# Retuned attention inner loop: shorter rounds, paired wide score matmuls, one stacked-query tile, prefetched input blocks, and row-maxima split moved to other engines

A Trainium2 kernel in Tile, reviewed for correctness before it was run.

## The reference

~~~python
import numpy as np
import jax
import jax.numpy as jnp
def _softmax(x, axis=-1):
    return jax.nn.softmax(x, axis=axis)
def _gelu(x):
    return jax.nn.gelu(x, approximate=True)
def _silu(x):
    return jax.nn.silu(x)
def _sigmoid(x):
    return jax.nn.sigmoid(x)
def _layernorm(x, axis=-1, eps=1e-05):
    m = jnp.mean(x, axis=axis, keepdims=True)
    v = jnp.var(x, axis=axis, keepdims=True)
    return (x - m) / jnp.sqrt(v + eps)
def _scatter_add(tgt, idx, src, axis=0):
    return tgt.at[idx].add(src)
def _segment_sum(src, seg, n):
    return jax.ops.segment_sum(src, seg, n)
kernel_name = 'mk_seq_preln_d1_jaxref_r4_3aadac'
def setup_inputs(seed: int=0):
    np.random.seed(seed)
    _w = jnp.asarray
    def _L0_attn_setup():
        import jax, jax.numpy as jnp
        import numpy as np
        B, S, D = (4, 256, 512)
        H, G = (16, 2)
        HD = D // H
        def rotate_half(x):
            x1, x2 = (x[..., :x.shape[-1] // 2], x[..., x.shape[-1] // 2:])
            return jnp.concatenate([-x2, x1], axis=-1)
        key = jax.random.key(seed)
        ks = jax.random.split(key, 9)
        scale = 0.02
        return {'x': jax.random.normal(ks[0], (B, S, D), jnp.float32), 'wq': jax.random.normal(ks[1], (D, D), jnp.float32) * scale, 'bq': jnp.zeros((D,), jnp.float32), 'wk': jax.random.normal(ks[2], (D, G * HD), jnp.float32) * scale, 'bk': jnp.zeros((G * HD,), jnp.float32), 'wv': jax.random.normal(ks[3], (D, G * HD), jnp.float32) * scale, 'bv': jnp.zeros((G * HD,), jnp.float32), 'wo': jax.random.normal(ks[4], (D, D), jnp.float32) * scale, 'bo': jnp.zeros((D,), jnp.float32)}
    _L0_attn_in = _L0_attn_setup()
    def _L0_ffn_setup():
        import jax, jax.numpy as jnp
        import numpy as np
        E4M3_MAX = 448.0
        def _quant_e4m3(t):
            amax = jnp.max(jnp.abs(t)).astype(jnp.float32)
            scale = jnp.maximum(amax / E4M3_MAX, 1e-12)
            fp8 = (t.astype(jnp.float32) / scale).astype(jnp.float8_e4m3fn)
            return (fp8, scale)
        def _scaled_mm(a_fp8, b_fp8, sa, sb):
            acc = jnp.matmul(a_fp8.astype(jnp.float32), b_fp8.astype(jnp.float32))
            return (acc * (sa * sb)).astype(jnp.bfloat16)
        key = jax.random.key(seed)
        k1, k2 = jax.random.split(key)
        x = jax.random.normal(k1, (4, 512, 512), dtype=jnp.bfloat16)
        weight = (jax.random.normal(k2, (512, 512), dtype=jnp.bfloat16) * 0.02).astype(jnp.bfloat16)
        return {'x': x, 'weight': weight}
    _L0_ffn_in = _L0_ffn_setup()
    _d = {'L0_attn_x': _L0_attn_in['x'], 'L0_attn_wq': _L0_attn_in['wq'], 'L0_attn_bq': _L0_attn_in['bq'], 'L0_attn_wk': _L0_attn_in['wk'], 'L0_attn_bk': _L0_attn_in['bk'], 'L0_attn_wv': _L0_attn_in['wv'], 'L0_attn_bv': _L0_attn_in['bv'], 'L0_attn_wo': _L0_attn_in['wo'], 'L0_attn_bo': _L0_attn_in['bo'], 'L0_ffn_weight': _L0_ffn_in['weight']}
    _x0 = _d['L0_attn_x']
    _d['L0_attn_x'] = jax.random.normal(jax.random.fold_in(jax.random.key(seed), 1), (2, 2048, 512), dtype=_x0.dtype)
    del _x0
    return _d
def reference(L0_attn_x, L0_attn_wq, L0_attn_bq, L0_attn_wk, L0_attn_bk, L0_attn_wv, L0_attn_bv, L0_attn_wo, L0_attn_bo, L0_ffn_weight):
    def _L0_attn_ref(x, wq, bq, wk, bk, wv, bv, wo, bo):
        import jax, jax.numpy as jnp
        import numpy as np
        B, S, D = (4, 256, 512)
        H, G = (16, 2)
        HD = D // H
        def rotate_half(x):
            x1, x2 = (x[..., :x.shape[-1] // 2], x[..., x.shape[-1] // 2:])
            return jnp.concatenate([-x2, x1], axis=-1)
        b, s, d = x.shape
        hd = HD
        q = (x @ wq + bq).reshape(b, s, H, hd)
        k = (x @ wk + bk).reshape(b, s, G, hd)
        v = (x @ wv + bv).reshape(b, s, G, hd)
        inv_freq = 1.0 / 2500 ** (jnp.arange(0, hd, 2, dtype=jnp.float32) / hd)
        t = jnp.arange(s, dtype=jnp.float32)
        freqs = jnp.outer(t, inv_freq)
        freqs = jnp.concatenate([freqs, freqs], -1)
        sin = jnp.sin(freqs)[:, None, :]
        cos = jnp.cos(freqs)[:, None, :]
        q = q * cos + rotate_half(q) * sin
        q = q * hd ** (-0.5)
        k = k * cos + rotate_half(k) * sin
        reps = H // G
        k_exp = jnp.repeat(k, reps, axis=2)
        v_exp = jnp.repeat(v, reps, axis=2)
        scores = jnp.einsum('bqhd,bkhd->bhqk', q, k_exp) * hd ** (-0.5)
        attn = jax.nn.softmax(scores, axis=-1)
        out = jnp.einsum('bhqk,bkhd->bqhd', attn, v_exp).reshape(b, s, d)
        return out @ wo + bo
    def _L0_ffn_ref(x, weight):
        import jax, jax.numpy as jnp
        import numpy as np
        E4M3_MAX = 448.0
        def _quant_e4m3(t):
            amax = jnp.max(jnp.abs(t)).astype(jnp.float32)
            scale = jnp.maximum(amax / E4M3_MAX, 1e-12)
            fp8 = (t.astype(jnp.float32) / scale).astype(jnp.float8_e4m3fn)
            return (fp8, scale)
        def _scaled_mm(a_fp8, b_fp8, sa, sb):
            acc = jnp.matmul(a_fp8.astype(jnp.float32), b_fp8.astype(jnp.float32))
            return (acc * (sa * sb)).astype(jnp.bfloat16)
        w_fp8, w_scale = _quant_e4m3(weight)
        x2d = x.reshape(-1, x.shape[-1])
        x_fp8, x_scale = _quant_e4m3(x2d)
        out2d = _scaled_mm(x_fp8, w_fp8.T, x_scale, w_scale)
        return out2d.reshape(*x.shape[:-1], out2d.shape[-1])
    x = L0_attn_x
    x = x + _L0_attn_ref(_layernorm(x, axis=-1), L0_attn_wq, L0_attn_bq, L0_attn_wk, L0_attn_bk, L0_attn_wv, L0_attn_bv, L0_attn_wo, L0_attn_bo)
    x = x + _L0_ffn_ref(_layernorm(x, axis=-1), L0_ffn_weight)
    return x
_drawn_inputs = setup_inputs
def setup_inputs(seed=0):
    import zlib
    import numpy as np
    out = dict(_drawn_inputs(seed))
    spreads = {'L0_attn_bq': (0.0, 0.8),
     'L0_attn_bk': (0.0, 0.8),
     'L0_attn_bv': (0.0, 0.1),
     'L0_attn_bo': (0.0, 0.1)}
    factors = {'L0_attn_wq': 8.0, 'L0_attn_wk': 8.0, 'L0_attn_wv': 8.0}
    for name, (base, spread) in spreads.items():
        noise = np.random.default_rng([zlib.crc32(name.encode()), seed]).standard_normal(out[name].shape)
        drawn = base * np.exp(spread * noise) if base else spread * noise
        out[name] = jnp.asarray(drawn.astype(out[name].dtype))
    for name, factor in factors.items():
        out[name] = (out[name] * factor).astype(out[name].dtype)
    return out
~~~

## The kernel before

This version passed the check below.

~~~python
from contextlib import ExitStack
import concourse.bass as bass
import concourse.tile as tile
from concourse import bass_isa, mybir
from concourse._compat import with_exitstack
from concourse.masks import make_identity
F32 = mybir.dt.float32
F32R = mybir.dt.float32r
BF16 = mybir.dt.bfloat16
U32 = mybir.dt.uint32
AF = mybir.ActivationFunctionType
ALU = mybir.AluOpType
AX = mybir.AxisListType
P = 128
HEADS = 16
GROUPS = 2
HD = 32
TB = 512
NT = TB // P
EPS = 1e-5
E4M3_MAX = 448.0
@with_exitstack
def preln_attn_fp8_ffn_kernel(
    ctx: ExitStack,
    tc: tile.TileContext,
    x: bass.AP,
    wq: bass.AP,
    bq: bass.AP,
    wk: bass.AP,
    bk: bass.AP,
    wv: bass.AP,
    bv: bass.AP,
    wo: bass.AP,
    bo: bass.AP,
    w_ffn: bass.AP,
    cos_t: bass.AP,
    sin_t: bass.AP,
    rot_t: bass.AP,
    out: bass.AP,
):
    nc = tc.nc
    B, S, D = x.shape
    NB = S // TB
    NTS = S // P
    NKB = S // TB
    DC = D // P
    NBLK = B * NB
    QUADS = HEADS // 4
    KD = GROUPS * HD
    SCALE = 1.0 / HD
    HB = 256
    HT = HB // P
    HALVES = TB // HB
    ROUND = 4
    ROUNDS = NTS // ROUND
    LEAD = 3
    const = ctx.enter_context(tc.tile_pool(name="const", bufs=1))
    xpool = ctx.enter_context(tc.tile_pool(name="x", bufs=2))
    keys = ctx.enter_context(tc.tile_pool(name="keys", bufs=1))
    wide = ctx.enter_context(tc.tile_pool(name="wide", bufs=1))
    ppool = ctx.enter_context(tc.tile_pool(name="p", bufs=8))
    papool = ctx.enter_context(tc.tile_pool(name="pa", bufs=3))
    w2 = ctx.enter_context(tc.tile_pool(name="w2", bufs=6))
    cs = ctx.enter_context(tc.tile_pool(name="cs", bufs=1))
    small = ctx.enter_context(tc.tile_pool(name="small", bufs=4))
    dram = ctx.enter_context(tc.tile_pool(name="dram", bufs=1, space=bass.MemoryType.DRAM))
    ps_t = ctx.enter_context(tc.tile_pool(name="ps_t", bufs=1, space=bass.MemoryType.PSUM))
    ps_s = ctx.enter_context(tc.tile_pool(name="ps_s", bufs=2, space=bass.MemoryType.PSUM))
    ps_av = ctx.enter_context(tc.tile_pool(name="ps_av", bufs=1, space=bass.MemoryType.PSUM))
    ps_work = ctx.enter_context(tc.tile_pool(name="ps_work", bufs=1, space=bass.MemoryType.PSUM))
    def t2(name, dtype=F32):
        return w2.tile([P, TB], dtype, tag="w2", name=name)
    spread = [0]
    def bank(name, dtype=F32):
        shape = [P, TB * 4 // mybir.dt.size(dtype)] if dtype != F32 else [P, TB]
        if attending[0]:
            return ps_work.tile(shape, dtype, tag="work", name=name)
        spread[0] += 1
        kind = spread[0] % 4
        if kind < 2:
            return ps_t.tile([P, TB], F32, tag="EO"[kind], name=name)
        if kind == 2:
            return ps_work.tile([P, TB], F32, tag="work", name=name)
        return ps_av.tile([P, TB], F32, tag="av", name=name)
    attending = [False]
    x_in = x.rearrange("b (n t p) d -> (b n) p t d", t=NT, p=P)
    y_out = out.rearrange("b (n t p) d -> (b n) p t d", t=NT, p=P)
    def load_x(n, name):
        t = xpool.tile([P, NT, D], F32, tag="x", name=f"x_{name}_{n}")
        nc.sync.dma_start(t, x_in[n])
        return t
    x0 = load_x(0, "kv")
    wk_sb = const.tile([P, DC, KD], F32, tag="wk", name="wk_sb")
    nc.scalar.dma_start(wk_sb, wk.rearrange("(c p) n -> p c n", p=P))
    wv_sb = const.tile([P, DC, KD], F32, tag="wv", name="wv_sb")
    nc.scalar.dma_start(wv_sb, wv.rearrange("(c p) n -> p c n", p=P))
    rot_sb = const.tile([P, P], F32, tag="rot", name="rot_sb")
    nc.scalar.dma_start(rot_sb, rot_t)
    wq_sb = const.tile([P, DC, D], F32, tag="wq", name="wq_sb")
    nc.scalar.dma_start(wq_sb, wq.rearrange("(c p) n -> p c n", p=P))
    bq_sb = const.tile([P, DC], F32, tag="bq", name="bq_sb")
    bk_sb = const.tile([KD, 1], F32, tag="bk", name="bk_sb")
    with nc.allow_non_contiguous_dma(reason="biases onto partitions"):
        nc.scalar.dma_start(bq_sb, bq.rearrange("(c p) -> p c", p=P))
        nc.scalar.dma_start(bk_sb, bk.rearrange("(p o) -> p o", o=1))
    bv_sb = const.tile([P, KD], F32, tag="bv", name="bv_sb")
    nc.scalar.dma_start(bv_sb, bv.partition_broadcast(P))
    wo_sb = const.tile([P, DC, D], F32, tag="wo", name="wo_sb")
    nc.scalar.dma_start(wo_sb, wo.rearrange("(c p) n -> p c n", p=P))
    bo_sb = const.tile([P, D], F32, tag="bo", name="bo_sb")
    nc.scalar.dma_start(bo_sb, bo.partition_broadcast(P))
    ident = const.tile([P, P], F32, tag="ident", name="ident")
    make_identity(nc, ident)
    ident_bf = const.tile([P, P], BF16, tag="ident_bf", name="ident_bf")
    nc.vector.tensor_copy(ident_bf, ident)
    neg_half = const.tile([P, NT], F32, tag="neg_half", name="neg_half")
    nc.gpsimd.memset(neg_half, -0.5)
    ones = const.tile([P, HD], F32, tag="ones", name="ones")
    nc.gpsimd.memset(ones, 1.0)
    sel = const.tile([P, 4, P], F32R, tag="sel", name="sel")
    nc.gpsimd.memset(sel.bitcast(F32), 0.0)
    for j in range(4):
        nc.gpsimd.memset(sel[j * HD : j * HD + 2, j, :].bitcast(F32), -1.0)
    mrow = const.tile([P, HB], F32R, tag="mrow", name="mrow")
    nc.gpsimd.memset(mrow.bitcast(F32), 0.0)
    def layernorm_stats(src, mean, rstd, name):
        stats = small.tile([P, NT, 6], F32, tag="stats", name=f"stats_{name}")
        mv = small.tile([P, NT, 2], F32, tag="mv", name=f"mv_{name}")
        for i in range(NT):
            nc.vector.bn_stats(stats[:, i, :], src[:, i, :])
            nc.vector.bn_aggr(mv[:, i, :], stats[:, i, :])
            if i % 2:
                yield
        var = small.tile([P, NT], F32, tag="var", name=f"var_{name}")
        nc.vector.tensor_scalar(var, mv[:, :, 1], EPS, None, ALU.add)
        nc.vector.tensor_copy(mean, mv[:, :, 0])
        nc.gpsimd.tensor_tensor(rstd, var, neg_half, ALU.pow)
    def quantized_scale(amax, scale, inv):
        whole = small.tile([P, 1], F32, tag="whole", name="whole")
        nc.gpsimd.partition_all_reduce(whole, amax, P, bass_isa.ReduceOp.max)
        nc.vector.tensor_scalar(scale, whole, 1.0 / E4M3_MAX, 1e-12, ALU.mult, ALU.max)
        nc.vector.reciprocal(inv, scale)
    def round_e4m3(dst, v, magic):
        nc.vector.tensor_scalar(
            magic.bitcast(U32), v.bitcast(U32), 0x7F800000, None, ALU.bitwise_and
        )
        nc.vector.tensor_scalar(magic, magic, 2.0**-6, 1.5 * 2.0**20, ALU.max, ALU.mult)
        nc.gpsimd.tensor_tensor(v, v, magic, ALU.add)
        nc.vector.tensor_tensor(dst, v, magic, ALU.subtract)
    def halves(src, rows, name):
        hi = t2(f"hi_{name}", F32R)
        lo = t2(f"lo_{name}", F32R)
        nc.scalar.copy(hi[:rows], src)
        nc.gpsimd.tensor_tensor(lo[:rows], src, hi[:rows].bitcast(F32), ALU.subtract)
        return hi, lo
    mean1 = const.tile([P, NBLK, NT], F32, tag="mean1", name="mean1")
    rstd1 = const.tile([P, NBLK, NT], F32, tag="rstd1", name="rstd1")
    def load_tables(n):
        blk = n % NB
        csb = cs.tile([P, 2, TB], F32, tag="cs", name=f"cs_{n}")
        nc.sync.dma_start(csb[:, 0, :], cos_t[:, blk * TB : (blk + 1) * TB])
        nc.sync.dma_start(csb[:, 1, :], sin_t[:, blk * TB : (blk + 1) * TB])
        return csb
    def normalized(n, xt, xnT, name):
        def normalize(i):
            xn = t2(f"xn_{name}_{i}")
            nc.vector.tensor_scalar(
                xn,
                xt[:, i, :],
                mean1[:, n, i : i + 1],
                rstd1[:, n, i : i + 1],
                ALU.subtract,
                ALU.mult,
            )
            return xn
        xn = normalize(0)
        yield
        for i in range(NT):
            ahead = normalize(i + 1) if i + 1 < NT else None
            tp = bank(f"tp_{name}_{i}")
            for c in range(DC):
                nc.tensor.transpose(tp[:, c * P : (c + 1) * P], xn[:, c * P : (c + 1) * P], ident)
            nc.scalar.copy(
                xnT[:, :, i * P : (i + 1) * P], tp.rearrange("p (c t) -> p c t", c=DC)
            )
            xn = ahead
            yield
    def product(dst, lhs, rhs):
        for c in range(DC):
            nc.tensor.matmul(dst, lhs(c), rhs(c), start=(c == 0), stop=(c == DC - 1))
            if c < DC - 1:
                yield
    def rope(dst, src, bias, rows, csb, name):
        q = t2(f"q_{name}")
        nc.scalar.activation(q[:rows], src[:rows], AF.Identity, bias=bias)
        yield
        r = bank(f"r_{name}")
        nc.tensor.matmul(r[:rows], rot_sb[:rows, :rows], q[:rows], start=True, stop=True)
        u = t2(f"u_{name}")
        nc.vector.tensor_tensor(u[:rows], r[:rows], csb[:rows, 1, :], ALU.mult)
        nc.gpsimd.tensor_tensor(q[:rows], q[:rows], csb[:rows, 0, :], ALU.mult)
        nc.gpsimd.tensor_tensor(dst, u[:rows], q[:rows], ALU.add)
        yield
    kS, dkS, kS_far, dkS_far, vX = {}, {}, {}, {}, {}
    kx = const.tile([KD, HB + TB], F32, tag="kx", name="kx")
    def key_tile(what, b, g):
        return keys.tile([P, S], F32R, tag=f"{what}{g}", name=f"{what}_{b}_{g}")
    for g in range(GROUPS):
        kS[0, g] = key_tile("kS", 0, g)
        dkS[0, g] = key_tile("dkS", 0, g)
        for b in range(1, B):
            for what, far in (("kS", kS_far), ("dkS", dkS_far)):
                far[b, g] = dram.tile(
                    [P, S], F32, tag=f"{what}_far_{b}_{g}", name=f"{what}_far_{b}_{g}"
                )
    def fetch_keys(what, b, g):
        near, far = (kS, kS_far) if what == "kS" else (dkS, dkS_far)
        near[b, g] = key_tile(what, b, g)
        nc.sync.dma_start(near[b, g].bitcast(F32), far[b, g])
    def project_kv(n, xt=None):
        b, blk = divmod(n, NB)
        if xt is None:
            xt = load_x(n, "kv")
            yield
            yield
        csb = load_tables(n)
        yield from layernorm_stats(xt, mean1[:, n, :], rstd1[:, n, :], f"1_{n}")
        yield
        xnT = wide.tile([P, DC, TB], F32, tag="xnT", name=f"xnT_kv_{n}")
        yield from normalized(n, xt, xnT, f"kv_{n}")
        if b not in vX:
            vX[b] = wide.tile([P, NTS, GROUPS, HD], F32, tag="vX", name=f"vX_{b}", bufs=2)
        pk = bank(f"pk_{n}")
        yield from product(pk[:KD], lambda c: wk_sb[:, c, :], lambda c: xnT[:, c, :])
        if blk == 0:
            nc.gpsimd.memset(kx[:, :HB], 0.0)
        else:
            nc.gpsimd.tensor_copy(kx[:, :HB], kx[:, TB:])
        yield from rope(kx[:, HB:], pk, bk_sb, KD, csb, f"k_{n}")
        for i in range(NT):
            pv = bank(f"pv_{n}_{i}")
            for c in range(DC):
                nc.tensor.matmul(
                    pv[:, :KD],
                    xnT[:, c, i * P : (i + 1) * P],
                    wv_sb[:, c, :],
                    start=(c == 0),
                    stop=(c == DC - 1),
                )
            nc.vector.tensor_tensor(
                vX[b][:, blk * NT + i, :, :],
                pv[:, :KD].rearrange("p (g d) -> p g d", g=GROUPS),
                bv_sb.rearrange("p (g d) -> p g d", g=GROUPS),
                ALU.add,
            )
            yield
        cols = slice(blk * TB, (blk + 1) * TB)
        for what, near, far in (("k", kS, kS_far), ("dk", dkS, dkS_far)):
            if what == "k":
                src = kx[:, HB:]
            else:
                src = t2(f"dk_{n}")[:KD]
                nc.gpsimd.tensor_tensor(src, kx[:, HB:], kx[:, :TB], ALU.subtract)
            hi, lo = halves(src, KD, f"{what}_{n}")
            for g in range(GROUPS):
                for r in range(4):
                    part = (lo if r >= 2 else hi)[g * HD : (g + 1) * HD, :].bitcast(F32)
                    rows = slice(r * HD, (r + 1) * HD)
                    if b == 0:
                        nc.sync.dma_start(near[b, g][rows, cols].bitcast(F32), part)
                    else:
                        nc.sync.dma_start(far[b, g][rows, cols], part)
            yield
    q_raw = {}
    def project_q(n):
        xt = load_x(n, "q")
        csb = load_tables(n)
        yield
        yield
        xnT = wide.tile([P, DC, TB], F32, tag="xnT", name=f"xnT_q_{n}")
        yield from normalized(n, xt, xnT, f"q_{n}")
        q = wide.tile([P, QUADS, TB], F32, tag="q", name=f"q_{n}", bufs=2)
        for m in range(QUADS):
            pq = bank(f"pq_{n}_{m}")
            yield from product(
                pq, lambda c, m=m: wq_sb[:, c, m * P : (m + 1) * P], lambda c: xnT[:, c, :]
            )
            yield from rope(q[:, m, :], pq, bq_sb[:, m : m + 1], P, csb, f"q_{n}_{m}")
        q_raw[n] = q
    quads = [(n, quad) for n in range(NBLK) for quad in range(QUADS)]
    units = [(k, half) for k in range(len(quads)) for half in range(HALVES)]
    qst = {}
    def stack_queries(k):
        n, quad = quads[k]
        hi, lo = halves(q_raw[n][:, quad, :], P, f"q_{n}_{quad}")
        qst[k] = []
        for j in range(4):
            t = wide.tile([P, TB], F32R, tag=f"qst{j}", name=f"qst_{k}_{j}", bufs=2)
            for r in range(4):
                part = (lo if r % 2 else hi)[j * HD : (j + 1) * HD, :].bitcast(F32)
                nc.sync.dma_start(t[r * HD : (r + 1) * HD, :].bitcast(F32), part)
            qst[k].append(t)
    def batch(k):
        return quads[k][0] // NB
    def group(k):
        return quads[k][1] // (QUADS // GROUPS)
    def scores_for_maxima():
        for u, (k, half) in enumerate(units):
            part = small.tile([P, HT, 4, NKB], F32, tag="part", name=f"part_{u}", bufs=3)
            for i in range(HT):
                for kb in range(NKB):
                    for j in range(4):
                        s = ps_s.tile([P, TB], F32, tag="s", name=f"s_{u}_{i}_{kb}_{j}")
                        at = (half * HT + i) * P
                        nc.tensor.matmul(
                            s,
                            qst[k][j][:, at : at + P],
                            kS[batch(k), group(k)][:, kb * TB : (kb + 1) * TB],
                            start=True,
                            stop=True,
                        )
                        nc.vector.tensor_reduce(part[:, i, j, kb : kb + 1], s, AX.X, ALU.max)
                        if j == 1:
                            yield u
                    if (i, kb) == (HT - 1, NKB - 1):
                        mview = mrow.rearrange("p (i j r) -> p i j r", i=HT, j=4)
                        mx = small.tile([P, HT, 4], F32, tag="mx", name=f"mx_{u}")
                        nc.vector.tensor_reduce(mx, part, AX.X, ALU.max)
                        nc.vector.tensor_copy(mview[:, :, :, 0], mx)
                        nc.vector.tensor_tensor(
                            mview[:, :, :, 1], mx, mview[:, :, :, 0].bitcast(F32), ALU.subtract
                        )
                    yield u
    maxima = {}
    def gather_maxima(u):
        tp = ps_s.tile([P, TB], F32, tag="s", name=f"mtp_{u}")
        for i in range(HT):
            nc.tensor.transpose(
                tp[:, i * P : (i + 1) * P], mrow[:, i * P : (i + 1) * P].bitcast(F32), ident
            )
        mT = wide.tile([P, HB], F32R, tag="mT", name=f"mT_{u}")
        nc.scalar.copy(mT, tp[:, :HB])
        maxima[u] = mT
    mean2 = const.tile([P, NBLK, NT], F32, tag="mean2", name="mean2")
    rstd2 = const.tile([P, NBLK, NT], F32, tag="rstd2", name="rstd2")
    amax2 = const.tile([P, NBLK * NT], F32, tag="amax2", name="amax2")
    y_far = [
        dram.tile([P, NT, D], F32, tag=f"y_far_{n}", name=f"y_far_{n}") for n in range(NBLK)
    ]
    def finish_block(n, attn):
        xt = load_x(n, "res")
        for _ in range(2):
            yield
        for i in range(NT):
            nc.gpsimd.tensor_tensor(xt[:, i, :], xt[:, i, :], bo_sb, ALU.add)
            po = bank(f"po_{n}_{i}")
            yield from product(
                po, lambda c, i=i: attn[:, c, i * P : (i + 1) * P], lambda c: wo_sb[:, c, :]
            )
            nc.vector.tensor_tensor(xt[:, i, :], po, xt[:, i, :], ALU.add)
            yield
        nc.sync.dma_start(y_far[n], xt)
        yield from layernorm_stats(xt, mean2[:, n, :], rstd2[:, n, :], f"2_{n}")
        yield
        for i in range(NT):
            t = t2(f"xn2_{n}_{i}")
            nc.vector.tensor_scalar(
                t,
                xt[:, i, :],
                mean2[:, n, i : i + 1],
                rstd2[:, n, i : i + 1],
                ALU.subtract,
                ALU.mult,
            )
            nc.vector.tensor_reduce(
                amax2[:, n * NT + i : n * NT + i + 1], t, AX.X, ALU.max, apply_absolute_value=True
            )
            yield
    w_scale = const.tile([P, 1], F32, tag="w_scale", name="w_scale")
    wT = const.tile([P, DC, D], BF16, tag="wT", name="wT")
    def prepare_weight():
        w_all = xpool.tile([P, DC, D], BF16, tag="x", name="w_ffn")
        w = [w_all[:, o, :] for o in range(DC)]
        wmax = small.tile([P, DC], F32, tag="wmax", name="wmax")
        nc.sync.dma_start(w_all, w_ffn.rearrange("(c p) k -> p c k", p=P))
        yield
        yield
        for o in range(DC):
            nc.vector.tensor_reduce(
                wmax[:, o : o + 1], w[o], AX.X, ALU.max, apply_absolute_value=True
            )
            yield
        wmax1 = small.tile([P, 1], F32, tag="wmax1", name="wmax1")
        nc.vector.tensor_reduce(wmax1, wmax, AX.X, ALU.max)
        inv = const.tile([P, 1], F32, tag="winv", name="winv")
        quantized_scale(wmax1, w_scale, inv)
        yield
        for o in range(DC):
            v = t2(f"w_scaled_{o}")
            nc.vector.tensor_scalar(v, w[o], inv, None, ALU.mult)
            magic = t2(f"w_magic_{o}")
            round_e4m3(w[o], v, magic)
            yield
            yield
            tp = ps_work.tile([P, DC, P], BF16, tag="work", name=f"wtp_{o}")
            for c in range(DC):
                nc.tensor.transpose(tp[:, c, :], w[o][:, c * P : (c + 1) * P], ident_bf)
            nc.scalar.copy(wT[:, :, o * P : (o + 1) * P], tp)
            yield
    def run(steps):
        for _ in steps:
            pass
    run(project_kv(0, x0))
    run(project_q(0))
    stack_queries(0)
    for n in range(1, NB):
        run(project_kv(n))
    stack_queries(1)
    scores = scores_for_maxima()
    for _ in range(HT * NKB * 2):
        next(scores)
    gather_maxima(0)
    attending[0] = True
    queue = []
    attn_of = {}
    def work():
        while queue:
            try:
                next(queue[0])
                return
            except StopIteration:
                queue.pop(0)
    def enqueue(u):
        k, half = units[u]
        n, quad = quads[k]
        if half == 0 and quad == 0:
            if n + 1 < NBLK:
                queue.append(project_q(n + 1))
            if NB + n < NBLK:
                queue.append(project_kv(NB + n))
            if n == NB:
                queue.append(prepare_weight())
        if half == 0:
            if k + 1 < len(quads) and k + 1 not in qst:
                while quads[k + 1][0] not in q_raw:
                    work()
                stack_queries(k + 1)
            b = batch(k)
            if b + 1 < B and n == (b + 1) * NB - 1:
                if quad == 2:
                    fetch_keys("kS", b + 1, 0)
                    fetch_keys("dkS", b + 1, 0)
            if b > 0 and n == b * NB and quad == 0:
                fetch_keys("kS", b, 1)
                fetch_keys("dkS", b, 1)
    finishing = []
    def finish_heads(u, avs):
        k, half = units[u]
        n, quad = quads[k]
        both = w2.tile([P, 2, HB], F32, tag="w2", name=f"both_{u}")
        nc.scalar.copy(both, avs)
        yield
        for c in range(HB // P):
            piece = both[:, 1, c * P : (c + 1) * P]
            nc.vector.reciprocal(piece, piece)
            yield
        nc.gpsimd.tensor_tensor(
            attn_of[n][:, quad, half * HB : (half + 1) * HB], both[:, 0, :], both[:, 1, :], ALU.mult
        )
        if quad == QUADS - 1 and half == HALVES - 1:
            queue.append(finish_block(n, attn_of.pop(n)))
    def step_finishing():
        for f in list(finishing):
            if next(f, "end") == "end":
                finishing.remove(f)
    def columns(u, chunks, probs, pairs, avs):
        k, half = units[u]
        for kc, p in zip(chunks, probs):
            for j in range(4):
                nc.tensor.matmul(
                    avs[j * HD : (j + 1) * HD, 0, :],
                    vX[batch(k)][:, kc, group(k), :],
                    p[:, j, :],
                    start=(kc == 0),
                    stop=(kc == NTS - 1),
                    tile_position=(0, j * HD),
                    skip_group_check=True,
                )
        for i, pa in enumerate(pairs):
            for j in range(4):
                nc.tensor.matmul(
                    avs[j * HD : (j + 1) * HD, 1, :],
                    ones,
                    pa[:, j, :],
                    start=False,
                    stop=(chunks[-1] == NTS - 1 and i == len(pairs) - 1),
                    tile_position=(0, j * HD),
                    skip_group_check=True,
                )
    def add_pair(u, kc, a, b):
        pa = papool.tile([P, 4, HB], F32, tag="pa", name=f"pa_{u}_{kc}")
        nc.gpsimd.tensor_tensor(pa, a, b, ALU.add)
        return pa
    def close_round(before):
        u, r, chunks, probs, pairs = before
        if r == 0:
            avs_of[u] = ps_av.tile([P, 2, HB], F32, tag="av", name=f"avs_{u}")
        columns(u, chunks, probs, pairs, avs_of[u])
        if r == ROUNDS - 1:
            f = finish_heads(u, avs_of.pop(u))
            next(f)
            finishing.append(f)
    avs_of = {}
    before = None
    with tc.manual_schedule():
        for _ in range(LEAD):
            next(scores)
        for u, (k, half) in enumerate(units):
            n, quad = quads[k]
            if half == 0 and quad == 0:
                attn_of[n] = wide.tile(
                    [P, QUADS, TB], F32, tag="attn", name=f"attn_{n}", bufs=2
                )
            enqueue(u)
            banks = [
                ps_t.tile([P, 4, HB], F32, tag="EO"[parity], name=f"T_{u}_{parity}")
                for parity in range(2)
            ]
            for r in range(ROUNDS):
                chunks = list(range(r * ROUND, (r + 1) * ROUND))
                probs, pairs = [], []
                for slot, kc in enumerate(chunks):
                    T = banks[kc % 2]
                    if kc < 2:
                        for j in range(4):
                            nc.tensor.matmul(
                                T[:, j, :],
                                sel[:, j, :],
                                maxima[u],
                                start=(j % 2 == 0),
                                stop=True,
                                skip_group_check=True,
                            )
                    for j in range(4):
                        nc.tensor.matmul(
                            T[:, j, :],
                            dkS[batch(k), group(k)][:, kc * P : (kc + 1) * P],
                            qst[k][j][:, half * HB : (half + 1) * HB],
                            start=False,
                            stop=True,
                            skip_group_check=True,
                        )
                    p = ppool.tile([P, 4, HB], F32, tag="p", name=f"p_{u}_{kc}")
                    nc.scalar.activation(p, T, AF.Exp, scale=SCALE)
                    probs.append(p)
                    next(scores, None)
                    step_finishing()
                    if slot == 1:
                        pairs.append(add_pair(u, kc, *probs[:2]))
                    if slot in (1, 2) or (slot == 3 and n < NB):
                        work()
                    if r == ROUNDS - 1 and slot == 3 and u + 1 < len(units):
                        gather_maxima(u + 1)
                if before is not None:
                    close_round(before)
                pairs.append(add_pair(u, kc, *probs[2:]))
                before = (u, r, chunks, probs, pairs)
        close_round(before)
        while finishing:
            step_finishing()
        while queue:
            work()
    xmax = small.tile([P, 1], F32, tag="xmax", name="xmax")
    nc.vector.tensor_reduce(xmax, amax2, AX.X, ALU.max)
    x_scale = small.tile([P, 1], F32, tag="x_scale", name="x_scale")
    x_inv = small.tile([P, 1], F32, tag="x_inv", name="x_inv")
    quantized_scale(xmax, x_scale, x_inv)
    y_scale = small.tile([P, 1], F32, tag="y_scale", name="y_scale")
    nc.vector.tensor_tensor(y_scale, x_scale, w_scale, ALU.mult)
    for n in range(NBLK):
        yt = wide.tile([P, NT, D], F32, tag="attn", name=f"y_{n}", bufs=2)
        nc.sync.dma_start(yt, y_far[n])
        for half in range(NT // 2):
            v = ppool.tile([P, 2, D], F32, tag="p", name=f"v8_{n}_{half}")
            magic = ppool.tile([P, 2, D], F32, tag="p", name=f"magic_{n}_{half}")
            xq = ppool.tile([P, 2, D], BF16, tag="p", name=f"xq_{n}_{half}")
            for h in range(2):
                i = 2 * half + h
                nc.vector.tensor_scalar(
                    v[:, h, :],
                    yt[:, i, :],
                    mean2[:, n, i : i + 1],
                    rstd2[:, n, i : i + 1],
                    ALU.subtract,
                    ALU.mult,
                )
            nc.vector.tensor_scalar(v, v, x_inv, None, ALU.mult)
            round_e4m3(xq, v, magic)
            for h in range(2):
                i = 2 * half + h
                tp = ps_s.tile([P, DC, P], BF16, tag="s", name=f"xtp_{n}_{i}")
                for c in range(DC):
                    nc.tensor.transpose(tp[:, c, :], xq[:, h, c * P : (c + 1) * P], ident_bf)
                xqT = w2.tile([P, DC, P], BF16, tag="w2", name=f"xqT_{n}_{i}")
                nc.scalar.copy(xqT, tp)
                py = ps_t.tile([P, D], F32, tag="EO"[i % 2], name=f"py_{n}_{i}")
                for c in range(DC):
                    nc.tensor.matmul(
                        py, xqT[:, c, :], wT[:, c, :], start=(c == 0), stop=(c == DC - 1)
                    )
                y = w2.tile([P, D], BF16, tag="w2", name=f"y_{n}_{i}")
                nc.scalar.activation(y, py, AF.Copy, scale=y_scale)
                nc.gpsimd.tensor_tensor(yt[:, i, :], yt[:, i, :], y, ALU.add)
        nc.sync.dma_start(y_out[n], yt)
_INS = [
    "L0_attn_x",
    "L0_attn_wq",
    "L0_attn_bq",
    "L0_attn_wk",
    "L0_attn_bk",
    "L0_attn_wv",
    "L0_attn_bv",
    "L0_attn_wo",
    "L0_attn_bo",
    "L0_ffn_weight",
]
_OUTS = [((2, 2048, 512), "float32")]
def _tables(seq):
    import numpy as np
    exponent = np.arange(0, HD, 2, dtype=np.float32) / np.float32(HD)
    inv_freq = np.float32(1.0) / np.power(np.float64(2500), exponent).astype(np.float32)
    freqs = np.outer(inv_freq, np.arange(seq, dtype=np.float32)).astype(np.float32)
    freqs = np.tile(freqs, (P // (HD // 2), 1))
    rot = np.zeros((P, P), np.float32)
    for m in range(P):
        lower = m % HD < HD // 2
        rot[m + HD // 2 if lower else m - HD // 2, m] = -1.0 if lower else 1.0
    return {"cos": np.cos(freqs), "sin": np.sin(freqs), "rot": rot}
def kernel(**inputs):
    import numpy as _np
    import concourse.bacc as _bacc
    import concourse.tile as _tile
    from concourse import mybir as _mybir
    from concourse.bass_utils import run_bass_kernel_spmd as _run
    nc = _bacc.Bacc("TRN2", target_bir_lowering=False, num_devices=1)
    arrays, args = {}, []
    given = {name: inputs[name] for name in _INS}
    given.update(_tables(inputs["L0_attn_x"].shape[1]))
    for name, a in given.items():
        a = _np.ascontiguousarray(a)
        arrays[f"in_{name}_dram"] = a
        args.append(nc.dram_tensor(f"in_{name}_dram", a.shape, _mybir.dt.from_np(a.dtype), kind="ExternalInput").ap())
    for i, (shape, dtype) in enumerate(_OUTS):
        dt = _mybir.dt.from_np(_np.dtype(dtype))
        args.append(nc.dram_tensor(f"out_{i}_dram", shape, dt, kind="ExternalOutput").ap())
    with _tile.TileContext(nc) as tc:
        preln_attn_fp8_ffn_kernel(tc, *args)
    r = _run(nc, [arrays], core_ids=[0])
    return r.results[0]["out_0_dram"]
~~~

## The change

The change retunes the fused pre-LN attention and FP8 FFN kernel without changing its arithmetic. Rounds shrink from four key chunks to two, and the four 256-column difference matmuls per chunk become two 512-column ones reading a single stacked-query tile. Input blocks, residual blocks and the FFN weight are now loaded when a block starts, through three x slots paid for by two fewer probability slots, so the background generators no longer spend steps waiting on DMA. The hi/lo split of the row maxima moves from the Vector engine to the Scalar and GpSimd engines.

~~~diff
--- before.py
+++ after.py
@@ -50,16 +50,16 @@
     SCALE = 1.0 / HD
     HB = 256
     HT = HB // P
     HALVES = TB // HB
-    ROUND = 4
+    ROUND = 2
     ROUNDS = NTS // ROUND
-    LEAD = 3
+    LEAD = 4
     const = ctx.enter_context(tc.tile_pool(name="const", bufs=1))
-    xpool = ctx.enter_context(tc.tile_pool(name="x", bufs=2))
+    xpool = ctx.enter_context(tc.tile_pool(name="x", bufs=3))
     keys = ctx.enter_context(tc.tile_pool(name="keys", bufs=1))
     wide = ctx.enter_context(tc.tile_pool(name="wide", bufs=1))
-    ppool = ctx.enter_context(tc.tile_pool(name="p", bufs=8))
+    ppool = ctx.enter_context(tc.tile_pool(name="p", bufs=6))
     papool = ctx.enter_context(tc.tile_pool(name="pa", bufs=3))
     w2 = ctx.enter_context(tc.tile_pool(name="w2", bufs=6))
     cs = ctx.enter_context(tc.tile_pool(name="cs", bufs=1))
     small = ctx.enter_context(tc.tile_pool(name="small", bufs=4))
@@ -216,14 +216,10 @@
     def fetch_keys(what, b, g):
         near, far = (kS, kS_far) if what == "kS" else (dkS, dkS_far)
         near[b, g] = key_tile(what, b, g)
         nc.sync.dma_start(near[b, g].bitcast(F32), far[b, g])
-    def project_kv(n, xt=None):
+    def project_kv(n, xt):
         b, blk = divmod(n, NB)
-        if xt is None:
-            xt = load_x(n, "kv")
-            yield
-            yield
         csb = load_tables(n)
         yield from layernorm_stats(xt, mean1[:, n, :], rstd1[:, n, :], f"1_{n}")
         yield
         xnT = wide.tile([P, DC, TB], F32, tag="xnT", name=f"xnT_kv_{n}")
@@ -271,12 +267,10 @@
                     else:
                         nc.sync.dma_start(far[b, g][rows, cols], part)
             yield
     q_raw = {}
-    def project_q(n):
-        xt = load_x(n, "q")
+    def project_q(n, xt):
         csb = load_tables(n)
-        yield
         yield
         xnT = wide.tile([P, DC, TB], F32, tag="xnT", name=f"xnT_q_{n}")
         yield from normalized(n, xt, xnT, f"q_{n}")
         q = wide.tile([P, QUADS, TB], F32, tag="q", name=f"q_{n}", bufs=2)
@@ -292,15 +286,13 @@
     qst = {}
     def stack_queries(k):
         n, quad = quads[k]
         hi, lo = halves(q_raw[n][:, quad, :], P, f"q_{n}_{quad}")
-        qst[k] = []
+        qst[k] = wide.tile([P, 4, TB], F32R, tag="qst", name=f"qst_{k}", bufs=2)
         for j in range(4):
-            t = wide.tile([P, TB], F32R, tag=f"qst{j}", name=f"qst_{k}_{j}", bufs=2)
             for r in range(4):
                 part = (lo if r % 2 else hi)[j * HD : (j + 1) * HD, :].bitcast(F32)
-                nc.sync.dma_start(t[r * HD : (r + 1) * HD, :].bitcast(F32), part)
-            qst[k].append(t)
+                nc.sync.dma_start(qst[k][r * HD : (r + 1) * HD, j, :].bitcast(F32), part)
     def batch(k):
         return quads[k][0] // NB
     def group(k):
         return quads[k][1] // (QUADS // GROUPS)
@@ -313,9 +305,9 @@
                         s = ps_s.tile([P, TB], F32, tag="s", name=f"s_{u}_{i}_{kb}_{j}")
                         at = (half * HT + i) * P
                         nc.tensor.matmul(
                             s,
-                            qst[k][j][:, at : at + P],
+                            qst[k][:, j, at : at + P],
                             kS[batch(k), group(k)][:, kb * TB : (kb + 1) * TB],
                             start=True,
                             stop=True,
                         )
@@ -325,10 +317,10 @@
                     if (i, kb) == (HT - 1, NKB - 1):
                         mview = mrow.rearrange("p (i j r) -> p i j r", i=HT, j=4)
                         mx = small.tile([P, HT, 4], F32, tag="mx", name=f"mx_{u}")
                         nc.vector.tensor_reduce(mx, part, AX.X, ALU.max)
-                        nc.vector.tensor_copy(mview[:, :, :, 0], mx)
-                        nc.vector.tensor_tensor(
+                        nc.scalar.copy(mview[:, :, :, 0], mx)
+                        nc.gpsimd.tensor_tensor(
                             mview[:, :, :, 1], mx, mview[:, :, :, 0].bitcast(F32), ALU.subtract
                         )
                     yield u
     maxima = {}
@@ -346,12 +338,9 @@
     amax2 = const.tile([P, NBLK * NT], F32, tag="amax2", name="amax2")
     y_far = [
         dram.tile([P, NT, D], F32, tag=f"y_far_{n}", name=f"y_far_{n}") for n in range(NBLK)
     ]
-    def finish_block(n, attn):
-        xt = load_x(n, "res")
-        for _ in range(2):
-            yield
+    def finish_block(n, xt, attn):
         for i in range(NT):
             nc.gpsimd.tensor_tensor(xt[:, i, :], xt[:, i, :], bo_sb, ALU.add)
             po = bank(f"po_{n}_{i}")
             yield from product(
@@ -377,15 +366,11 @@
             )
             yield
     w_scale = const.tile([P, 1], F32, tag="w_scale", name="w_scale")
     wT = const.tile([P, DC, D], BF16, tag="wT", name="wT")
-    def prepare_weight():
-        w_all = xpool.tile([P, DC, D], BF16, tag="x", name="w_ffn")
+    def prepare_weight(w_all):
         w = [w_all[:, o, :] for o in range(DC)]
         wmax = small.tile([P, DC], F32, tag="wmax", name="wmax")
-        nc.sync.dma_start(w_all, w_ffn.rearrange("(c p) k -> p c k", p=P))
-        yield
-        yield
         for o in range(DC):
             nc.vector.tensor_reduce(
                 wmax[:, o : o + 1], w[o], AX.X, ALU.max, apply_absolute_value=True
             )
@@ -410,12 +395,12 @@
     def run(steps):
         for _ in steps:
             pass
     run(project_kv(0, x0))
-    run(project_q(0))
+    run(project_q(0, x0))
     stack_queries(0)
     for n in range(1, NB):
-        run(project_kv(n))
+        run(project_kv(n, load_x(n, "kv")))
     stack_queries(1)
     scores = scores_for_maxima()
     for _ in range(HT * NKB * 2):
         next(scores)
@@ -429,18 +414,25 @@
                 next(queue[0])
                 return
             except StopIteration:
                 queue.pop(0)
+    x_res = {}
     def enqueue(u):
         k, half = units[u]
         n, quad = quads[k]
         if half == 0 and quad == 0:
+            if NB + n < NBLK:
+                queue.append(project_kv(NB + n, load_x(NB + n, "kv")))
             if n + 1 < NBLK:
-                queue.append(project_q(n + 1))
-            if NB + n < NBLK:
-                queue.append(project_kv(NB + n))
+                queue.append(project_q(n + 1, load_x(n + 1, "q")))
+            if n > 0:
+                x_res[n - 1] = load_x(n - 1, "res")
             if n == NB:
-                queue.append(prepare_weight())
+                w_all = xpool.tile([P, DC, D], BF16, tag="x", name="w_ffn")
+                nc.sync.dma_start(w_all, w_ffn.rearrange("(c p) k -> p c k", p=P))
+                queue.append(prepare_weight(w_all))
+        if u == len(units) - 1:
+            x_res[n] = load_x(n, "res")
         if half == 0:
             if k + 1 < len(quads) and k + 1 not in qst:
                 while quads[k + 1][0] not in q_raw:
                     work()
@@ -467,9 +459,9 @@
         nc.gpsimd.tensor_tensor(
             attn_of[n][:, quad, half * HB : (half + 1) * HB], both[:, 0, :], both[:, 1, :], ALU.mult
         )
         if quad == QUADS - 1 and half == HALVES - 1:
-            queue.append(finish_block(n, attn_of.pop(n)))
+            queue.append(finish_block(n, x_res.pop(n), attn_of.pop(n)))
     def step_finishing():
         for f in list(finishing):
             if next(f, "end") == "end":
                 finishing.remove(f)
@@ -527,9 +519,10 @@
                 for parity in range(2)
             ]
             for r in range(ROUNDS):
                 chunks = list(range(r * ROUND, (r + 1) * ROUND))
-                probs, pairs = [], []
+                probs = []
+                next(scores, None)
                 for slot, kc in enumerate(chunks):
                     T = banks[kc % 2]
                     if kc < 2:
                         for j in range(4):
@@ -540,31 +533,31 @@
                                 start=(j % 2 == 0),
                                 stop=True,
                                 skip_group_check=True,
                             )
-                    for j in range(4):
+                    for j in range(0, 4, 2):
                         nc.tensor.matmul(
-                            T[:, j, :],
+                            T[:, j : j + 2, :],
                             dkS[batch(k), group(k)][:, kc * P : (kc + 1) * P],
-                            qst[k][j][:, half * HB : (half + 1) * HB],
+                            qst[k][:, j : j + 2, half * HB : (half + 1) * HB],
                             start=False,
                             stop=True,
                             skip_group_check=True,
                         )
                     p = ppool.tile([P, 4, HB], F32, tag="p", name=f"p_{u}_{kc}")
                     nc.scalar.activation(p, T, AF.Exp, scale=SCALE)
                     probs.append(p)
-                    next(scores, None)
-                    step_finishing()
-                    if slot == 1:
-                        pairs.append(add_pair(u, kc, *probs[:2]))
-                    if slot in (1, 2) or (slot == 3 and n < NB):
+                    if slot == 0:
+                        step_finishing()
                         work()
-                    if r == ROUNDS - 1 and slot == 3 and u + 1 < len(units):
-                        gather_maxima(u + 1)
+                pairs = [add_pair(u, r, *probs)]
+                if r == ROUNDS - 1 and u + 1 < len(units):
+                    gather_maxima(u + 1)
+                next(scores, None)
+                if n < NB and r % 4 == 1:
+                    work()
                 if before is not None:
                     close_round(before)
-                pairs.append(add_pair(u, kc, *probs[2:]))
                 before = (u, r, chunks, probs, pairs)
         close_round(before)
         while finishing:
             step_finishing()
~~~

## The check

The check is the build for the chip, then a run in the instruction-level simulator with its race detector on. The run must end, and the outputs must be finite and agree with the reference within bounds. The ways it can end:

A. it passes
B. a data race: two accesses to the same memory (SBUF, PSUM or DRAM) that nothing orders, a PSUM bank conflict among them
C. a semaphore race: a wait that different increments can meet, or an increment or clear that is not ordered with a wait and can change what the wait sees
D. deadlock or hang: instructions wait on each other for ever, whether the build finds the cycle, the simulator stops, or the run times out
E. NaN or inf turns up in an output or on the way
F. wrong values: finite, but they differ from the reference by more than the check allows
G. a read of memory that was never written or still holds another tile's data, or an access out of bounds
H. the build refuses the kernel: no space, an operand or instruction that the hardware rules do not allow, or a check of the builder such as low-precision accumulation
I. the chip stops the program with an error

## The review, before the run

The riskiest area is slot pressure inside `tc.manual_schedule()`. There a tile written before its slot's last reader is emitted can deadlock the build, if that reader waits behind the write.

**x slots (`bufs=3`).** Generator lengths in yields are: `project_kv` 2+1+5+3+2+4+2 = 19, `project_q` 1+5+20 = 26, `finish_block` 16+2+1+4 = 23, `prepare_weight` 4+1+12 = 17. `work()` runs 8+2 = 10 times per unit while `n < NB` and 8 times afterwards. That is 80 or 64 calls per block.
- n=0: 45 of 80, drained.
- n=1..3: 19+26+23 = 68 of 80. All three x tiles are dead before the next three loads.
- n=4: 26+17+23 = 66 of 64. At u=40 `finish_block(3)` still owes two steps that read `xt`, while q6 and res4 are being loaded. q5 and `w_ffn` are finished, so three tiles are live on three slots. It fits if a freed slot is taken in any order, which is how slots come from the free pool. Strict rotation would put res4 on res3's slot. This place deserves the least trust.
- n=5: 2+26+23 = 51 of 64, drained. n=6 needs 49 and n=7 needs 23. res7 loads at u=63.

**Generator order.** `project_kv` now precedes `project_q`. `fetch_keys("kS", 1, 0)` at u=28 needs kv7's far writes. There have been 40 calls by then and 19 are needed. `q_raw[n+1]` is ready by call 46, before the 60 available at quad 3. `mean1` for block 4 comes from kv4 in n=0, long before q4. `x_res[n-1]` is set at the block's first unit, and `finish_heads` pops it three rounds later.

**Score look-ahead.** `scores` yields 16 times per unit and is advanced twice in each of 8 rounds. With `LEAD = 4`, `gather_maxima(u + 1)` runs after 4+15 = 19 steps. Unit u+1's `mrow` is therefore complete, and unit u+2's write is 13 steps away. `mT` has one slot, but its readers (`kc < 2`) are past.

**qst.** Two 8 KiB slots replace eight 2 KiB ones. `stack_queries(k+1)` reuses the slot of k−1, whose last matmuls are in unit 2k−1, already emitted. Look-ahead reaches `qst[k+1]` only late in unit 2k, after stacking.

**p, pa, w2.** At most 4 of 6 p tiles are live (the previous round plus the current one), and 2 of 3 pa. `both` spans three `work()` calls, which add at most 5 w2 tiles (`k` 2, `dk` 3), so 6 of 6 fit.

**PSUM.** E and O take two banks each, s two, av one, work one: eight. `T[:, j : j + 2, :]` is 512 fp32, exactly one bank. The `sel` matmuls with `start=(j % 2 == 0)` set all of that bank's written-bits before the wide matmul accumulates with `start=False`. The PSUM page of the Trainium skill states that rule for cleared and set bits.
- In `columns`, kc==0 clears each quadrant of av before the `ones` matmuls overwrite the second half.
- `avs` is copied out in the closing call, before the next unit's `close_round` with r==0 allocates it again.

**Shapes and space.** x grows by 8 KiB and p shrinks by 8 KiB; qst is unchanged. The moving operand is [128, 2, 256], matching the output. Every `add_pair` gets exactly two probs. All eight pairs reach the denominator, and its `stop` lands at chunk 15.

**mrow split.** `nc.scalar.copy` and `nc.gpsimd.tensor_tensor` already write F32R tiles in `halves`. Neither touches PSUM here, and mx, hi and lo are ordered by tracked accesses. A small error in the maximum cancels, since numerator and denominator share it.

**Races.** No raw semaphore is written by hand. Far keys and `y_far` are DRAM tiles, written before they are fetched in code order.

**Tail.** v, magic and xq need three p slots at a time, and six exist.

Chances: A 0.78, B 0.03, C 0.01, D 0.10, E 0.01, F 0.03, G 0.01, H 0.03, I 0.00.

Forecast: A.

## The result

The version passed the check. It also gave the right result on a Trainium2 chip.

## An earlier try

An earlier version of this change produced NaN or inf:

~~~text
NonfiniteError: kS_far_1_0_140 has 65536 nan elements, 25%
~~~

From that version to this one:

~~~diff
--- before.py
+++ after.py
@@ -420,12 +420,12 @@
         k, half = units[u]
         n, quad = quads[k]
         if half == 0 and quad == 0:
+            if NB + n < NBLK:
+                queue.append(project_kv(NB + n, load_x(NB + n, "kv")))
             if n + 1 < NBLK:
                 queue.append(project_q(n + 1, load_x(n + 1, "q")))
             if n > 0:
                 x_res[n - 1] = load_x(n - 1, "res")
-            if NB + n < NBLK:
-                queue.append(project_kv(NB + n, load_x(NB + n, "kv")))
             if n == NB:
                 w_all = xpool.tile([P, DC, D], BF16, tag="x", name="w_ffn")
                 nc.sync.dma_start(w_all, w_ffn.rearrange("(c p) k -> p c k", p=P))
~~~

## Why

The riskiest place is the far keys, and the earlier try decides it. In block n=3, `fetch_keys("kS", b + 1, 0)` and its `dkS` twin are emitted in `enqueue` when `quad == 2`, that is at u=28. Nothing there checks that `project_kv(7)` has run; only the queue order and the count of `work()` calls put its DMA writes earlier in code order.

A unit with `n < NB` calls `work()` eight times at `slot == 0` and twice at `r % 4 == 1`. Four units therefore give 40 calls before u=28. An ended generator costs no call, because `work` pops it and goes on. `project_kv` has 19 yields and `project_q` has 26. `finish_block(2)` joins the queue behind both. With kv first, 19 of 40 calls are needed.

The earlier try differed only in `enqueue`, where `project_q` was queued, and its block and the residual block were loaded, before `project_kv`. Then 26 calls went to q(4) and 14 to kv(7), which stopped at its first `pv` yield. The `k` writes come only in step 18. Blocks 4 to 6 had filled three quarters of the tile; the missing block is 128 × 512 = 65536 elements of 128 × 2048, exactly the "65536 nan elements, 25%" reported. By the same count, the kernel before needed 27 + 21 = 48 of 48 calls, so it had no spare. The new rounds dropped to 40 calls against 45 needed.

Queries have a guard that the far keys lack: `while quads[k + 1][0] not in q_raw:`. Putting q second therefore cannot let the stacking run ahead of q, and its 46 calls also fit before u=30.

The other places hold by counting:

- **Maxima.** `scores` yields 16 times a unit. With `LEAD = 4`, `gather_maxima(u + 1)` comes 19 steps in. Unit u+1 finished `mrow` by step 16, and unit u+2 rewrites it on the way to step 32. With no lead at all, 15 steps would gather the previous unit's row (not run).
- **PSUM.** `T[:, j : j + 2, :]` is 2 × 256 fp32, one whole bank, with j at 0 and 2. The `sel` matmul with `start=(j % 2 == 0)` clears the bank's bits; its odd partner overwrites the other half. Both halves are then set, so the wide `start=False` matmul adds. Starting the slice at j=1 would straddle two banks (not run).
- **qst.** `stack_queries(k + 1)` runs in unit 2k. The last readers of `qst[k - 1]` were emitted in unit 2k−1, so two slots are enough.
- **Probabilities.** Two of the previous round and two of the current one are live, four of six slots.
- **x.** At u=40 `finish_block(3)` still owes two steps that read `xt`, while q6 and res4 are being loaded: three live tiles on three slots.

The evidence does not settle how the x slots were handed out at u=40: the passing build fits res4 taking a free slot, and also a wait that the remaining Vector steps could satisfy. No run of the new rounds with two x slots, another LEAD or fewer `work()` calls is shown.

## On a chip

This version also gave the right result on a Trainium2 chip, so the simulator's pass was confirmed in that run; nothing shown tells how many runs were made or how timing varied. The PSUM page of the Trainium skill says written-bits persist from earlier kernels and that misuse raises no error. The code closes that point by opening its accumulation groups with `start` matmuls, or by following one in the same bank.

## The review in hindsight

The forecast was right. The deciding step was under generator order: "There have been 40 calls by then and 19 are needed." That is the ordering the earlier try broke.

The one weakness is ranking. The review gave least trust to the x slots and counted the generator order as printed without asking what the reverse order would give. 26 + 19 = 45 against 40 would have shown that this reordering was load-bearing, since the fetch has no guard such as the one for `q_raw`. Its low chances for E and G were right for this version, but the failure that actually happened in the earlier try lay there, not in a slot deadlock.

The look-ahead, `qst` and PSUM counts agree with the code.

## What to carry to other kernels

When background work is advanced a fixed number of steps per loop trip, any change to the cadence, to the yields or to the queue order must be recounted against every consumer emitted at a fixed trip. Look for consumers with no guard: dependency tracking orders only the accesses it has seen, so a fetch emitted ahead of its producer reads memory never written or old data. When a tool reports a share of bad elements, match it to a block size: here 25% named one missing block out of four.
